# A change to a kernel

A Trainium2 kernel in raw Bass. Each change is traced through the code before it is run; then its result is given, and at the end why.

## The inputs

From the reference program:

~~~python
kernel_name = 'mk_xattn_ffn_d2_seqx_r8_838e70'
~~~

The reference program's inputs, by name, type and shape:

~~~text
x: float32 [128, 64, 128]
ctx_1024: float32 [128, 64, 128]
L0_xattn_igate_w: float32 [8, 384]
L0_xattn_igate_b: float32 [8]
L0_xattn_fgate_w: float32 [8, 384]
L0_xattn_fgate_b: float32 [8]
L0_xattn_ln_scale: float32 [128]
L0_ffn_router_w: float32 [8, 128]
L0_ffn_experts_bias: float32 [8]
L0_ffn_w1: float32 [8, 128, 256]
L0_ffn_w3: float32 [8, 128, 256]
L0_ffn_w2: float32 [8, 256, 128]
L0_ffn_sw1: float32 [1, 128, 256]
L0_ffn_sw3: float32 [1, 128, 256]
L0_ffn_sw2: float32 [1, 256, 128]
L1_xattn_Wq: float32 [128, 128]
L1_xattn_bq: float32 [128]
L1_xattn_Wk: float32 [128, 128]
L1_xattn_bk: float32 [128]
L1_xattn_Wv: float32 [128, 128]
L1_xattn_bv: float32 [128]
L1_xattn_Wp: float32 [128, 128]
L1_xattn_bp: float32 [128]
L1_ffn_w1: float32 [8, 128, 352]
L1_ffn_w3: float32 [8, 128, 352]
L1_ffn_w2: float32 [8, 352, 128]
~~~

## The kernel

This version passes the check below. Parts that the changes do not touch are left out, as marked.

~~~python
from contextlib import ExitStack
import numpy as np
import concourse.bass as bass
from concourse import mybir
F32 = mybir.dt.float32
BF16 = mybir.dt.bfloat16
F16 = mybir.dt.float16
U32 = mybir.dt.uint32
ACT = mybir.ActivationFunctionType
ALU = mybir.AluOpType
AX = mybir.AxisListType
B, S, D = 128, 64, 128
TOKENS = B * S
P = 128
TILES = 4
GROUP = TILES * P
GB = GROUP // S
GROUPS = TOKENS // GROUP
PAIRS = B // 2
LN_EPS = 1e-5
# ... lines 21 to 31 left out
E0, HID0 = 8, 256
# ... lines 33 to 42 left out
ONE = 1
SLOT_TILES = 2 * TOKENS // GROUP + E0 - 1
REGION = TOKENS + GROUP
# ... lines 46 to 49 left out
class Steps:
    def __init__(self, eng, sem):
        self.eng, self.sem, self.base, self.n = eng, sem, 0, 0
# ... lines 53 to 58 left out
class Semaphores:
    def __init__(self):
        self.rooms, self.named = {}, {}
    def clear(self, sp, phase):
        for sem in self.named[phase]:
# ... lines 64 to 66 left out
class Room:
    def __init__(self, nc, ctx, sems, phase):
        self.nc, self.ctx, self.phase, self.all_sems, self.from_zero = nc, ctx, phase, [], []
        self.sems = sems.rooms.setdefault(phase, ExitStack())
        sems.named[phase] = self.all_sems
    def sb(self, name, shape, dt=F32):
        return self.ctx.enter_context(self.nc.sbuf_tensor(f"{self.phase}_{name}", shape, dt))
    def ps(self, name, shape):
        return self.ctx.enter_context(self.nc.psum_tensor(f"{self.phase}_{name}", shape, F32))
    def sem(self, name):
        self.all_sems.append(self.sems.enter_context(self.nc.semaphore(f"{self.phase}_{name}")))
        return self.all_sems[-1]
    def pool_dma_sem(self, name):
        sem = self.sem(name)
        self.from_zero.append(sem)
        return sem
    def start_at_one(self, sp):
        for sem in self.all_sems:
            if sem not in self.from_zero:
                sp.sem_inc(sem, ONE)
    def sem2(self, name):
        return [self.sem(f"{name}{k}") for k in range(2)]
# ... lines 89 to 92 left out
class SplitWeights:
    def __init__(self, nc, ctx, sems):
        r = self.room = Room(nc, ctx, sems, "split")
        N = UNITS0 * HID0
        self.names = ("w1", "w3", "w2")
        self.table = r.sb("table", [P, UNITS0, 6, HID0], F16)
        self.hi, self.lo = ([self.table[:, :, 2 * w + part, :] for w in range(3)] for part in range(2))
        self.tops, self.top = r.sb("tops", [P, 3]), r.sb("top", [P, 2])
        self.one, self.scales = r.sb("one", [1, 2]), r.sb("scales", [1, 4])
        self.ones, self.all, self.square = r.sb("ones", [1, P]), r.sb("all", [P, 4]), r.sb("square", [P, 1])
        self.unscale, self.to_hidden, self.y_unscale = (r.sb(n, [P, 1]) for n in ("unscale", "to_hidden", "y_unscale"))
        self.half, self.minus_half = r.sb("half", [P, 1]), r.sb("minus_half", [P, 1])
        self.ident = r.sb("ident", [P, P])
        self.loaded, self.step = r.sem("loaded"), r.sem("step")
        self.fed = r.sem("fed")
# ... lines 108 to 110 left out
    def load(self, sp, a):
        sp.dma_start(self.ident[:, :], a["ident"]).then_inc(self.loaded, 16)
        for w, name in enumerate(self.names):
            sp.dma_start(self.raw[w][:, :], a[name].rearrange("d e f -> d (e f)")).then_inc(self.loaded, 16)
# ... lines 115 to 159 left out
class HeadBuffers:
    def __init__(self, nc, ctx, sems):
        r = self.room = Room(nc, ctx, sems, "heads")
        self.vheads = [r.sb(f"vheads{k}", [P, GB, HP1, 2, VW1]) for k in range(3)]
# ... lines 164 to 171 left out
class LayerNorm:
    def __init__(self, r):
        self.sums = [r.sb(f"sums{k}", [P, TILES, 6]) for k in range(2)]
        self.mv = [r.sb(f"mv{k}", [P, TILES, 2]) for k in range(2)]
        self.rstd = [r.sb(f"rstd{k}", [P, TILES]) for k in range(2)]
        self.shifted = [r.sb(f"shifted{k}", [P, TILES]) for k in range(2)]
        self.power = r.sb("power", [P, TILES])
        self.shifted_done, self.sums_done = r.sem("shifted_done"), r.sem("sums_done")
        self.var_done, self.rstd_done = r.sem("var_done"), r.sem("rstd_done")
    def statistics(self, v, n, k, x):
        for t in range(TILES):
            ins = v.bn_stats(self.sums[k][:, t, :], x[:, t, :])
        ins.then_inc(self.sums_done, 1)
        v.wait_ge(self.sums_done, ONE + n + 1)
        apart(v)
        for t in range(TILES):
            ins = v.bn_aggr(self.mv[k][:, t, :], self.sums[k][:, t, :])
        ins.then_inc(self.var_done, 1)
    def apply(self, v, n, k, x, y):
        v.wait_ge(self.rstd_done, ONE + n + 1)
        for t in range(TILES):
            ins = v.tensor_scalar(y[:, t, :], x[:, t, :], self.mv[k][:, t, 0:1], self.rstd[k][:, t:t + 1],
                                  ALU.subtract, ALU.mult)
        return ins
    def power_const(self, pool):
        pool.memset(self.power[:, :], -0.5).then_inc(self.shifted_done, 1)
    def root(self, pool, n, k):
        pool.wait_ge(self.var_done, ONE + n + 1)
        pool.wait_ge(self.rstd_done, ONE + n)
        apart(pool)
        pool.tensor_scalar(self.shifted[k][:, :], self.mv[k][:, :, 1], LN_EPS, None, ALU.add).then_inc(self.shifted_done, 1)
        pool.wait_ge(self.shifted_done, ONE + n + 2)
        pool.tensor_tensor(self.rstd[k][:, :], self.shifted[k][:, :], self.power[:, :], ALU.pow).then_inc(self.rstd_done, 1)
    def roots(self, pool, groups):
        self.power_const(pool)
        with pool.Fori(0, groups // 2) as j:
            for k in range(2):
                self.root(pool, 2 * j + k, k)
# ... lines 210 to 231 left out
def whole(t):
    return t[(slice(None),) * len(t.shape)]
def tiles_of(dram, g):
    return dram[bass.ds(g * GROUP, GROUP), :].rearrange("(t p) d -> p t d", p=P)
class Early:
    def __init__(self, nc, ctx):
        buf = lambda name, shape: ctx.enter_context(nc.sbuf_tensor(f"early_{name}", shape, F32))
        self.xnT, self.ctxT = buf("xnT", [D, TOKENS]), buf("ctxT", [D, TOKENS])
        self.floor = buf("floor", [P, PAIRS, H0])
def phase_gates(nc, sems, a, s, res, early, heads, split):
    with ExitStack() as ctx:
        r = Room(nc, ctx, sems, "gates")
        ident = r.sb("ident", [P, P])
        wq, wk, wv, wkv = (r.sb(n, [D, 2 * H0]) for n in ("wq", "wk", "wv", "wkv"))
        bias = r.sb("bias", [2 * H0, 1])
        xn = [r.sb(f"xn{k}", [P, TILES, D]) for k in range(2)]
        rows = [r.sb(f"rows{k}", [2 * H0, GROUP]) for k in range(2)]
        ln = LayerNorm(r)
        psT = [r.ps(f"psT{k}", [P, GROUP]) for k in range(2)]
        psG = [r.ps(f"psG{k}", [P, GROUP]) for k in range(2)]
        const_in, blank = r.sem("const_in"), r.sem("blank")
        x_in, ctx_in = [r.sem(f"x_in{g}") for g in range(GROUPS)], [r.sem(f"ctx_in{g}") for g in range(GROUPS)]
        xn_done, turned, summed = r.sem("xn_done"), r.sem("turned"), r.sem("summed")
        xnT_done, rows_done, rows_stored = r.sem("xnT_done"), r.sem("rows_done"), r.sem2("rows_stored")
        consts = ((ident, "ident"), (wq, "gate_wq"), (wk, "gate_wk"), (wv, "gate_wv"), (bias, "gate_b"))
# ... lines 257 to 259 left out
        def group(g):
            return slice(g * TILES, (g + 1) * TILES)
        @block.sync
        def _(sp):
            r.start_at_one(sp)
            split.room.start_at_one(sp)
            def load_x(g):
                sp.dma_start(res.x[:, group(g), :], a["x"][tokens(g), :].rearrange("(t p) d -> p t d", p=P)).then_inc(x_in[g], 16)
            load_x(0)
            for dst, src in consts:
                sp.dma_start(dst[:, :], a[src]).then_inc(const_in, 16)
            load_x(1)
            for g in range(GROUPS):
                sp.dma_start(early.ctxT[:, tokens(g)], a["ctxT"][:, tokens(g)]).then_inc(ctx_in[g], 16)
# ... lines 274 to 283 left out
        def _(v):
            def statistics(g):
                v.wait_ge(x_in[g], ONE + 16)
                ln.statistics(v, g, g % 2, res.x[:, group(g), :])
            def normalise(g):
                if g >= 2:
                    v.wait_ge(turned, ONE + g - 1)
                ln.apply(v, g, g % 2, res.x[:, group(g), :], xn[g % 2]).then_inc(xn_done, 1)
            statistics(0)
            v.wait_ge(const_in, ONE + 16 * len(consts))
            v.tensor_tensor(wkv[:, :], wk[:, :], wv[:, :], ALU.add).then_inc(const_in, 1)
# ... lines 295 to 300 left out
        def _(pe):
            def turn(g):
                pe.wait_ge(xn_done, ONE + g + 1)
# ... lines 304 to 308 left out
            pe.wait_ge(const_in, ONE + 16 * len(consts) + 1)
            turn(0)
            for g in range(GROUPS):
# ... lines 312 to 318 left out
                pe.matmul(psG[g % 2][0:2 * H0, :], wq[:, :], early.xnT[:, tokens(g)], start=False, stop=True).then_inc(summed, 1)
        @block.scalar
        def _(act):
            def xnT_out(g):
                act.wait_ge(turned, ONE + g + 1)
                act.activation(early.xnT[:, tokens(g)], psT[g % 2][:, :], ACT.Copy).then_inc(xnT_done, 1)
            act.wait_ge(const_in, ONE + 16 * len(consts))
            xnT_out(0)
            for g in range(GROUPS):
# ... lines 328 to 332 left out
                act.activation(rows[g % 2][:, :], psG[g % 2][0:2 * H0, :], ACT.Identity, bias=bias[:, 0:1]).then_inc(rows_done, 1)
# ... lines 334 to 338 left out
def phase_decay(nc, sems, a, s, split, early):
    N = H0 * S
    with ExitStack() as ctx:
        r = Room(nc, ctx, sems, "decay")
        ident = r.sb("ident", [P, P])
# ... lines 344 to 352 left out
        gates_in, const_in = r.sem("gates_in"), r.sem("const_in")
# ... lines 354 to 358 left out
        def _(sp):
            sems.clear(sp, "gates")
            r.start_at_one(sp)
            sp.dma_start(gates[:, :], s["gates"].rearrange("b h t -> b (h t)")).then_inc(gates_in, 16)
            sp.dma_start(keep[:, :], a["scan_keep"]).then_inc(const_in, 16)
            sp.dma_start(drop[:, :], a["scan_drop"]).then_inc(const_in, 16)
            sp.dma_start(ident[:, :], a["ident"]).then_inc(const_in, 16)
# ... lines 366 to 372 left out
        def _(v):
            step = Steps(v, dve_step)
            v.wait_ge(gates_in, ONE + 16)
            v.scalar_tensor_tensor(out=t1[:, :], in0=fg, scalar=-1.0, in1=fg, op0=ALU.mult, op1=ALU.max).then_inc(dve_done, 1)
            v.wait_ge(act_step, ONE + 1)
            v.tensor_scalar(t3[:, :], t2[:, :], 1.0, None, ALU.add).then_inc(dve_done, 1)
            v.wait_ge(const_in, ONE + 48)
# ... lines 380 to 383 left out
            def part(whole, parts, n, done):
                v.tensor_copy(parts[:, n, :], whole[:, :]).then_inc(done, 1)
# ... lines 386 to 393 left out
            v.tensor_tensor(neg_max[:, :], neg_peak[:, :], cs[:, :], ALU.subtract).then_inc(dve_done, 1)
# ... lines 395 to 400 left out
        def _(act):
# ... lines 402 to 412 left out
            act.activation(early.floor[:, :, :], psE[:, :].rearrange("p (h i) -> p i h", h=H0), ACT.Exp)
            split.prepare_scalar(act)
            act.wait_ge(a_stored, ONE + 16 * 2 * NSPLIT)
        @block.tensor
        def _(pe):
            pe.wait_ge(const_in, ONE + 48)
            pe.wait_ge(dve_done, ONE + 3)
            for h in range(H0):
                for b2 in range(2):
                    ins = pe.matmul(psE[b2 * S:(b2 + 1) * S, h * PAIRS:(h + 1) * PAIRS], neg_max[:, h * S:(h + 1) * S],
                                    ident[:, b2::2], start=True, stop=True)
            ins.then_inc(turned, 1)
            split.prepare_tensor(pe, psW)
def phase_mlstm(nc, sems, a, s, early, res):
    N = H0 * S
    with ExitStack() as ctx:
        r = Room(nc, ctx, sems, "mlstm")
        ln_scale, qmask, kmask = r.sb("ln_scale", [P, D]), r.sb("qmask", [D, HP0]), r.sb("kmask", [D, 2])
        vmask = r.sb("vmask", [P, 2])
        keys = [r.sb(f"keys{k}", [D, GB, 2, S]) for k in range(2)]
# ... lines 433 to 442 left out
        ln = LayerNorm(r)
# ... lines 444 to 447 left out
        const_in, blank = r.sem("const_in"), r.sem("blank")
        a_in, m_in, packed_in = r.sem2("a_in"), r.sem2("m_in"), r.sem2("packed_in")
        queries_done, keys_done, vals_done = r.sem("queries"), r.sem("keys"), r.sem("vals")
# ... lines 451 to 456 stand in the diff
        def group(g):
            return slice(g * TILES, (g + 1) * TILES)
        @block.sync
        def _(sp):
            sems.clear(sp, "decay")
            r.start_at_one(sp)
            for k in range(2):
                sp.dma_start(dk[k][:, :], a["decay_keys"].bitcast(BF16)).then_inc(const_in, 16)
                sp.dma_start(dq[k][:, :, :], a["decay_queries"].bitcast(BF16)).then_inc(const_in, 16)
            for dst, src in ((qmask, "qmask0"), (kmask, "kmask0"), (vmask, "vmask0"), (ln_scale, "ln_scale")):
                sp.dma_start(dst[:, :], a[src]).then_inc(const_in, 16)
            def load_values(g):
# ... lines 469 to 479 left out
            sp.wait_ge(const_in, ONE + 16 * 8)
            for g in range(GROUPS):
                load_decay(g)
                if g >= 2:
                    load_values(g)
        @block.gpsimd
        def _(pool):
            def ones():
                pool.wait_ge(const_in, ONE + 16 * 8)
                for k in range(2):
# ... lines 490 to 492 left out
            def build(g):
# ... lines 494 to 496 left out
                for n in range(2):
                    ins = pool.tensor_scalar(vals[g % 2][:, :, n, 0:DH0], packed[g % 2][:, :, :], vmask[:, n:n + 1], None, ALU.mult)
                ins.then_inc(vals_done, 1)
            def begin(g):
                k = g % 2
                ln.root(pool, g, k)
                if g >= 2:
                    pool.wait_ge(y_done, ONE + g - 1)
                pool.tensor_scalar(minus[k][:, :], ln.mv[k][:, :, 0], -1.0, None, ALU.mult).then_inc(minus_done, 1)
                pool.wait_ge(minus_done, ONE + g + 1)
                pool.wait_ge(ln.rstd_done, ONE + g + 1)
                pool.tensor_tensor(start[k][:, :], minus[k][:, :], ln.rstd[k][:, :], ALU.mult).then_inc(start_done, 1)
            def finish(g):
                k = g % 2
                pool.wait_ge(y_done, ONE + g + 1)
                pool.tensor_tensor(y[k][:, :, :], y[k][:, :, :], ln_scale[:, :].unsqueeze(1).to_broadcast([P, TILES, D]),
                                   ALU.mult).then_inc(ys_done, 1)
                pool.wait_ge(ys_done, ONE + g + 1)
                pool.tensor_tensor(res.x[:, group(g), :], res.x[:, group(g), :], y[k][:, :, :], ALU.add).then_inc(tail_done, 1)
# ... lines 516 to 567 left out
        def _(act):
# ... lines 569 to 589 left out
            def normalise(g):
# ... lines 591 to 593 left out
                if g >= 2:
                    act.wait_ge(tail_done, ONE + g - 1)
# ... lines 596 to 599 left out
            act.wait_ge(const_in, ONE + 16 * 8)
# ... lines 601 to 619 left out
        def _(v):
            steps = Steps(v, norm_step)
            def weigh(g, i):
# ... lines 623 to 627 left out
                v.scalar_tensor_tensor(out=cT[c][:, :], in0=psS[c][:, :], scalar=float(DH0) ** -0.5,
                                       in1=decay[c][:, :], op0=ALU.mult, op1=ALU.mult).then_inc(cT_done, 1)
            def divide(g):
# ... lines 631 to 635 left out
                least = [early.floor[:, g * TILES + 2 * i:g * TILES + 2 * i + 2, :] for i in range(2)]
                for i in range(2):
                    ins = v.scalar_tensor_tensor(out=norm[:, halves[i], :], in0=sums[i], scalar=-1.0,
                                                 in1=least[i], op0=ALU.mult, op1=ALU.max)
# ... lines 640 to 643 left out
                steps(v.tensor_scalar(norm[:, :, :], norm[:, :, :], CELL_EPS, None, ALU.add))
# ... lines 645 to 647 left out
                for i in range(2):
                    iv = inv[:, halves[i], :].rearrange("p t h -> p (t h)").unsqueeze(2).to_broadcast([P, 2 * H0, DH0])
                    ins = v.tensor_tensor(h[k][:, halves[i], :].rearrange("p t (h w) -> p (t h) w", h=H0),
                                          flat[i][:, :, 0:DH0], iv, ALU.mult)
# ... lines 652 to 657 stand in the diff
                if g:
# ... lines 659 to 671 stand in the diff
    NB, NW = 5, 4
    with ExitStack() as ctx:
        r = Room(nc, ctx, sems, "moe")
        ident = r.sb("ident", [P, P])
        router, bias, iota = r.sb("router", [D, E0]), r.sb("bias", [P, E0]), r.sb("iota", [P, E0])
        earlier, every = r.sb("earlier", [P, P], BF16), r.sb("every", [P, P], BF16)
        region, steps512 = r.sb("region", [P, T4]), r.sb("steps512", [P, GROUPS])
        order, ones8 = r.sb("order", [P, SLOT_TILES]), r.sb("ones8", [P, E0])
        xn = [r.sb(f"xn{k}", [P, TILES, D]) for k in range(4)]
# ... lines 681 to 687 stand in the diff
        shift, moved = r.sb("shift", [P, E0]), r.sb("moved", [P, GROUPS * TILES, 2])
        either = [r.sb(f"either{k}", [P, TILES, E0], BF16) for k in range(2)]
        before_ = [r.sb(f"before{k}", [P, E0], BF16) for k in range(2)]
# ... lines 691 to 694 left out
        count, full = r.sb("count", [P, E0]), r.sb("full", [P, E0, GROUPS])
        tiles, ends = r.sb("tiles", [P, E0]), r.sb("ends", [P, E0])
        past, past_tiles = r.sb("past", [P, SLOT_TILES, E0]), r.sb("past_tiles", [P, SLOT_TILES, E0])
        owner, begun = r.sb("owner", [P, SLOT_TILES]), r.sb("begun", [P, SLOT_TILES])
        offset, first_row = r.sb("offset", [P, SLOT_TILES]), r.sb("first_row", [P, SLOT_TILES])
        rows, owners = r.sb("rows", [P, SLOT_TILES], U32), r.sb("owners", [P, SLOT_TILES], U32)
        tails, region8 = r.sb("tails", [P, E0], U32), r.sb("region8", [P, E0])
        act_g = [r.sb(f"act_g{c}", [P, GROUP]) for c in range(CH0)]
        hid = [[r.sb(f"hid{u}{c}", [P, GROUP]) for c in range(CH0)] for u in range(2)]
        h_hi = [[r.sb(f"h_hi{u}{c}", [P, GROUP], F16) for c in range(CH0)] for u in range(3)]
        h_lo = [[r.sb(f"h_lo{u}{c}", [P, GROUP], F16) for c in range(CH0)] for u in range(3)]
        wt = [r.sb(f"wt{k}", [P, 6, HID0], F16) for k in range(NW)]
        xs = [r.sb(f"xs{k}", [P, TILES, D]) for k in range(NB)]
        y = [r.sb(f"y{k}", [P, TILES, D]) for k in range(3)]
        psT, psR, psK = r.ps("psT", [P, GROUP]), r.ps("psR", [P, 512]), r.ps("psK", [P, 512])
        psG = [r.ps(f"psG{c}", [P, GROUP]) for c in range(CH0)]
        psU = [r.ps(f"psU{c}", [P, GROUP]) for c in range(CH0)]
        psY = r.ps("psY", [P, TILES, D])
        const_in, w_done = r.sem("const_in"), r.sem("w")
        blank_done, tails_done, tails_in = r.sem("blank"), r.sem("tails"), r.sem("tails_in")
        xn_done, turned, x_hi_done, x_lo_done = r.sem("xn"), r.sem("turned"), r.sem("x_hi"), r.sem("x_lo")
        routed, either_done, counted, placed = r.sem("routed"), r.sem("either"), r.sem("counted"), r.sem("placed")
        scattered = [r.pool_dma_sem(f"scattered{q}") for q in range(4)]
        up_done, silu_done, h_done = r.sem("up"), r.sem("silu"), r.sem2("h")
        hi_done, lo_done, y_done, added = r.sem2("hi"), r.sem2("lo"), r.sem("y"), r.sem("added")
        front_step, gap_done, tanh_done, map_done = r.sem("front_step"), r.sem("gap"), r.sem("tanh"), r.sem("map")
        xs_in = [r.sem(f"xs_in{k}") for k in range(NB)]
        y_out = [r.sem(f"y_out{k}") for k in range(3)]
        consts = ((ident, a["ident"]), (router, a["router"]), (bias, a["router_b"]), (iota, a["iota"]),
                  (earlier, a["earlier"].bitcast(BF16)), (every, a["every"].bitcast(BF16)), (region, a["region"]),
                  (region8, a["region8"]), (steps512, a["steps512"]), (order, a["order"]), (ones8, a["ones8"]))
        block = ctx.enter_context(nc.Block())
        def group(g):
            return slice(g * TILES, (g + 1) * TILES)
        @block.sync
        def _(sp):
            r.start_at_one(sp)
            for dst, src in consts:
                sp.dma_start(whole(dst), src).then_inc(const_in, 16)
            sp.wait_ge(blank_done, ONE + 1)
            sp.dma_start(s["xs"][E0 * REGION:SLOT_ROWS, :].rearrange("(p t) d -> p t d", p=P), y[0][:, :, :]).then_inc(tails_in, 16)
            sp.wait_ge(tails_done, ONE + 1)
            for e in range(E0):
                tail = sp.value_load(tails[0:1, e:e + 1], min_val=0, max_val=E0 * REGION - GROUP)
                sp.dma_start(s["xs"][bass.ds(tail, GROUP), :].rearrange("(p t) d -> p t d", p=P), y[0][:, :, :]).then_inc(tails_in, 16)
# ... lines 740 to 743 left out
            def load(j):
                b, u = j % NB, GROUPS + j
                row = sp.value_load(rows[0:1, j:j + 1], min_val=0, max_val=E0 * REGION)
                if j >= NB:
                    sp.wait_ge(turned, ONE + u - NB + 1)
                sp.dma_start(xs[b][:, :, :], s["xs"][bass.ds(row, GROUP), :].rearrange(
                    "(p t) d -> p t d", p=P)).then_inc(xs_in[b], 16)
# ... lines 751 to 756 left out
            for j in range(SLOT_TILES):
                if j + 4 < SLOT_TILES:
                    load(j + 4)
                store(j)
            for b in range(3):
                sp.wait_ge(y_out[b], ONE + 16 * len(range(b, SLOT_TILES, 3)))
        @block.gpsimd
        def _(pool):
            def scatter(g):
                pool.wait_ge(placed, ONE + g + 1)
                for t in range(TILES):
                    for n in range(2):
                        at = res.row[:, g * TILES + t, n:n + 1]
                        pool.indirect_dma_start(out=s["xs"], out_offset=bass.IndirectOffsetOnAxis(ap=at, axis=0),
                                                in_=xn[g % 4][:, t, :], in_offset=None).then_inc(scattered[g % 4], 16)
            def low_part(u):
                for c in range(CH0):
# ... lines 774 to 786 stand in the diff
        @block.tensor
        def _(pe):
            def turn(u):
                j = u - GROUPS
                if j < 0:
                    pe.wait_ge(xn_done, ONE + u + 1)
# ... lines 793 to 795 left out
                for t in range(TILES):
                    src = xn[u % 4] if j < 0 else xs[j % NB]
                    ins = pe.transpose(psT[:, t * P:(t + 1) * P], src[:, t, :], ident[:, :])
# ... lines 799 to 815 left out
            def total():
                pe.wait_ge(either_done, ONE + GROUPS + 1)
                pe.wait_ge(placed, ONE + GROUPS)
                pe.matmul(psK[:, 0:E0], every[:, :], before_[GROUPS % 2][:, :], start=True, stop=True).then_inc(counted, 1)
# ... lines 820 to 828 left out
            def up(u):
                pe.wait_ge(x_lo_done, ONE + u + 1)
                if u >= GROUPS:
                    pe.wait_ge(w_done, ONE + u - GROUPS + 1)
# ... lines 833 to 839 left out
            def down(u):
# ... lines 841 to 843 left out
                for t in range(TILES):
                    cols = slice(t * P, (t + 1) * P)
                    for c in range(CH0):
                        hi, lo = h_hi[u % 3][c][:, cols], h_lo[u % 3][c][:, cols]
                        pe.matmul(psY[:, t, :], hi, down_weights(u, 0, c), start=(c == 0), stop=False)
                        pe.matmul(psY[:, t, :], hi, down_weights(u, 1, c), start=False, stop=False)
                        ins = pe.matmul(psY[:, t, :], lo, down_weights(u, 0, c), start=False, stop=(c == CH0 - 1))
                ins.then_inc(y_done, 1)
            pe.wait_ge(const_in, ONE + 16 * len(consts))
            turn(0)
            route(0)
            for g in range(GROUPS):
                if g + 1 < GROUPS:
                    turn(g + 1)
                up(g)
# ... lines 859 to 876 left out
        def _(act):
# ... lines 878 to 886 left out
            def gate(u, c):
                act.wait_ge(up_done, ONE + CH0 * u + c + 1)
                act.wait_ge(h_done[c], ONE + u)
                act.activation(act_g[c][:, :], psG[c][:, :], ACT.Silu, scale=sw.unscale[:, 0:1]).then_inc(silu_done, 1)
# ... lines 891 to 914 left out
                gate(u, 1)
                high_part(u, 0)
            high_part(UNITS - 1, 1)
# ... lines 918 to 929 stand in the diff
                                       op0=ALU.mult, op1=ALU.subtract).then_inc(x_lo_done, 1)
            def choose(g):
                k = g % 2
                v.wait_ge(routed, ONE + g + 1)
                step(v.tensor_tensor(logits[:, :, :], psR[:, 0:T4].rearrange("p (t e) -> p t e", t=TILES),
                                     bias[:, :].unsqueeze(1).to_broadcast([P, TILES, E0]), ALU.add))
# ... lines 936 to 938 left out
                v.tensor_tensor(gap[:, group(g)], top[:, :, 0], top[:, :, 1], ALU.subtract).then_inc(gap_done, 1)
# ... lines 940 to 943 left out
                step(v.tensor_tensor(chosen[:, group(g), :, :], wheref[:, :, :].unsqueeze(3).to_broadcast([P, TILES, 2, E0]),
                                     iota[:, :].unsqueeze(1).unsqueeze(1).to_broadcast([P, TILES, 2, E0]), ALU.is_equal))
                if g >= 2:
                    v.wait_ge(counted, ONE + g - 1)
                v.tensor_tensor(either[k][:, :, :], chosen[:, group(g), 0, :], chosen[:, group(g), 1, :], ALU.add).then_inc(either_done, 1)
# ... lines 949 to 955 left out
            def place_(g):
# ... lines 957 to 963 left out
                v.tensor_copy(res.row[:, group(g), :], place[:, group(g), :]).then_inc(placed, 1)
            def gated(u, c):
# ... lines 966 to 968 left out
                v.scalar_tensor_tensor(out=hid[u % 2][c][:, :], in0=psU[c][:, :], scalar=sw.to_hidden[:, 0:1],
                                       in1=act_g[c][:, :], op0=ALU.mult, op1=ALU.mult).then_inc(h_done[c], 1)
            def low_part(u):
                for c in range(CH0):
                    v.wait_ge(hi_done[c], ONE + u + 1)
                    v.tensor_tensor(h_lo[u % 3][c][:, :], hid[u % 2][c][:, :], h_hi[u % 3][c][:, :],
                                    ALU.subtract).then_inc(lo_done[c], 1)
            def add(g):
                v.wait_ge(y_done, ONE + g + 1)
                v.scalar_tensor_tensor(out=res.x[:, group(g), :], in0=psY[:, :, :], scalar=sw.y_unscale[:, 0:1],
                                       in1=res.x[:, group(g), :], op0=ALU.mult, op1=ALU.add).then_inc(added, 1)
            def y_out_(u):
# ... lines 981 to 984 left out
                v.tensor_scalar(y[j % 3][:, :, :], psY[:, :, :], sw.y_unscale[:, 0:1], None, ALU.mult).then_inc(added, 1)
            def weights_of(j):
                owner_of = v.value_load(owners[0:1, j:j + 1], min_val=0, max_val=E0)
                v.tensor_copy(wt[j % NW][:, :, :], sw.table[:, bass.ds(owner_of, 1), :, :].rearrange(
                    "p e w h -> p (e w) h")).then_inc(w_done, 1)
            def map_tiles():
                v.wait_ge(counted, ONE + GROUPS + 1)
                step(v.tensor_copy(count[:, :], psK[:, 0:E0]))
                v.tensor_tensor(tails[:, :], count[:, :], region8[:, :], ALU.add).then_inc(tails_done, 1)
# ... lines 994 to 1002 left out
                step(v.tensor_reduce(begun[:, :], past_tiles[:, :, :], AX.X, ALU.add))
                step(v.tensor_tensor(offset[:, :], order[:, :], begun[:, :], ALU.subtract))
                step(v.tensor_scalar(offset[:, :], offset[:, :], float(GROUP), None, ALU.mult))
                step(v.scalar_tensor_tensor(out=first_row[:, :], in0=owner[:, :], scalar=float(REGION), in1=offset[:, :],
                                            op0=ALU.mult, op1=ALU.add))
                v.tensor_copy(owners[:, :], owner[:, :])
                v.tensor_scalar(rows[:, :], first_row[:, :], float(E0 * REGION), None, ALU.min).then_inc(map_done, 1)
                step(v.tensor_tensor(shift[:, :], ends[:, :], tiles[:, :], ALU.subtract))
                step(v.scalar_tensor_tensor(out=shift[:, :], in0=shift[:, :], scalar=float(GROUP), in1=region8[:, :],
                                            op0=ALU.mult, op1=ALU.subtract))
                step(v.tensor_tensor(chosen[:, :, :, :].rearrange("p g n e -> p (g n) e"),
                                     chosen[:, :, :, :].rearrange("p g n e -> p (g n) e"),
                                     shift[:, :].unsqueeze(1).to_broadcast([P, GROUPS * TILES * 2, E0]), ALU.mult))
                step(v.tensor_reduce(moved[:, :, :], chosen[:, :, :, :], AX.X, ALU.add))
                step(v.tensor_tensor(res.slot[:, :, :], place[:, :, :], moved[:, :, :], ALU.add))
            def shares():
                v.wait_ge(tanh_done, ONE + 1)
# ... lines 1020 to 1030 stand in the diff
            for g in range(GROUPS):
                if g + 1 < GROUPS:
                    low_x(g + 1)
                gated(g, 0)
# ... lines 1035 to 1042 stand in the diff
                    step(ins)
                    choose(g + 1)
                else:
                    ins.then_inc(either_done, 1)
                low_part(g)
                if g >= 2:
                    add(g - 2)
            map_tiles()
            add(GROUPS - 2)
            add(GROUPS - 1)
# ... lines 1053 to 1069 left out
def phase_attention(nc, sems, a, s, hb, res, ffn):
    HN, HM, HR = 2, 4, 2
    RH = D // HR
    with ExitStack() as ctx:
        r = Room(nc, ctx, sems, "attn")
        ident, identb = r.sb("ident", [P, P]), r.sb("identb", [P, P], BF16)
# ... lines 1076 to 1078 left out
        qbias, kbias, bias = r.sb("qbias", [D, HN]), r.sb("kbias", [D, HM]), r.sb("bias", [P, D])
# ... lines 1080 to 1082 left out
        xn, xnT = r.sb("xn", [P, TILES, D]), r.sb("xnT", [D, GROUP])
        ln = LayerNorm(r)
# ... lines 1085 to 1097 left out
        const_in, const_step = r.sem("const_in"), r.sem("const_step")
        ctx_in, stored = [r.sem(f"ctx_in{n}") for n in range(len(CTX_PARTS) - 1)], r.sem2("stored")
        picks_in = [r.pool_dma_sem(f"picks_in{k}") for k in range(2)]
        sum_step, x_done, xn_done, xb_done = r.sem("sum_step"), r.sem("x"), r.sem("xn"), r.sem("xb")
# ... lines 1102 to 1108 left out
        consts = tuple((t, a[n]) for t, n in (
# ... lines 1110 to 1113 left out
        def group(g):
            return slice(g * TILES, (g + 1) * TILES)
# ... lines 1116 to 1118 left out
        def _(sp):
            r.start_at_one(sp)
            ffn.room.start_at_one(sp)
            def load(n):
                part = slice(CTX_PARTS[n] * GROUP, CTX_PARTS[n + 1] * GROUP)
                sp.dma_start(ctxT[:, part], a["ctxT"][:, part]).then_inc(ctx_in[n], 16)
# ... lines 1125 to 1128 left out
            for dst, src in consts:
                sp.dma_start(whole(dst), src).then_inc(const_in, 16)
            for n in range(1, len(CTX_PARTS) - 1):
                load(n)
            for g in range(GROUPS):
                store(g)
                if g == GROUPS // 2:
                    sp.dma_start(ffn.ident[:, :], a["ident"]).then_inc(ffn.const_in, 16)
# ... lines 1137 to 1144 left out
        def _(pool):
# ... lines 1146 to 1153 left out
            def add_bias(g):
                pool.wait_ge(xn_done, ONE + g + 1)
                pool.tensor_tensor(res.x[:, group(g), :], res.x[:, group(g), :], bias[:, :].unsqueeze(1).to_broadcast([P, TILES, D]),
                                   ALU.add).then_inc(xb_done, 1)
# ... lines 1158 to 1171 left out
        def _(pe):
# ... lines 1173 to 1176 left out
            def turn(g):
                pe.wait_ge(xn_done, ONE + g + 1)
# ... lines 1179 to 1251 left out
            pe.wait_ge(const_in, ONE + 16 * len(consts))
# ... lines 1253 to 1291 left out
        def _(act):
            def k_out(g):
# ... lines 1294 to 1296 left out
                for m in range(HM):
                    ins = act.activation(keys[g % 3][:, :, m, :], psF[:, :].rearrange("p (b t) -> p b t", b=GB), ACT.Identity,
                                         bias=kbias[:, m:m + 1], scale=kmask[:, m:m + 1])
# ... lines 1300 to 1303 left out
            def q_out(g):
# ... lines 1305 to 1307 left out
                for n in range(HN):
                    ins = act.activation(queries[g % 3][:, :, n, :], psF[:, :].rearrange("p (b t) -> p b t", b=GB), ACT.Identity,
                                         bias=qbias[:, n:n + 1], scale=qmask[:, n:n + 1])
# ... lines 1311 to 1351 left out
        def _(v):
# ... lines 1353 to 1364 left out
            def statistics(g):
                v.wait_ge(x_done, ONE + g + 1)
                ln.statistics(v, g, g % 2, res.x[:, group(g), :])
# ... lines 1368 to 1387 left out
            def heads_out(g, i):
# ... lines 1389 to 1395 left out
                v.tensor_tensor(heads[:, i, :].rearrange("p (h w) -> p h w", w=DH1), o[:, :, 0:DH1],
                                inv[i % 2][:, :].unsqueeze(2).to_broadcast([P, H1, DH1]), ALU.mult).then_inc(heads_done, 1)
            def out_(g):
# ... lines 1399 to 1402 left out
                v.tensor_tensor(out[g % 2][:, :, :], psB[:, :].rearrange("p (t d) -> p t d", t=TILES), res.x[:, group(g), :],
                                ALU.add).then_inc(out_done, 1)
            v.wait_ge(const_in, ONE + 16 * len(consts))
            for n in range(HN):
                v.tensor_tensor(qbias[:, n:n + 1], bq[:, :], qmask[:, n:n + 1], ALU.mult).then_inc(const_step, 1)
            for m in range(HM):
                v.tensor_tensor(kbias[:, m:m + 1], bk[:, :], kmask[:, m:m + 1], ALU.mult).then_inc(const_step, 1)
            v.wait_ge(const_step, ONE + 7)
            v.tensor_tensor(bias[:, :], psB[:, 0:D], bp[:, :], ALU.add).then_inc(const_step, 1)
# ... lines 1412 to 1454 left out
class Ffn:
    def __init__(self, nc, ctx, sems):
        NC = len(CHUNKS1)
        r = self.room = Room(nc, ctx, sems, "ffn")
        self.ident = r.sb("ident", [P, P])
        self.w1 = [r.sb(f"w1{w}", [D, FF1]) for w in range(3)]
        self.w3 = [r.sb(f"w3{w}", [D, FF1]) for w in range(3)]
        self.w2 = [r.sb(f"w2{w}", [P, NC, D]) for w in range(3)]
        self.x = [r.sb(f"x{q}", [P, TILES, D]) for q in range(4)]
        self.xn = r.sb("xn", [P, TILES, D])
        self.ln = LayerNorm(r)
        self.const_in, self.w_in, self.x_in = r.sem("const_in"), [r.sem(f"w_in{w}") for w in range(3)], [r.sem(f"x_in{q}") for q in range(4)]
        self.xn_done, self.turned, self.xnT_done = r.sem("xn"), r.sem("turned"), r.sem("xnT")
        self.up_done, self.silu_done, self.h_done = r.sem("up"), r.sem("silu"), r.sem("h")
        self.y_done, self.out_done, self.stored = r.sem("y"), r.sem("out"), r.sem2("stored")
    def load(self, sp, s, p):
        for h in range(2):
            sp.dma_start(self.x[p % 4][h * S:(h + 1) * S, :, :], unit_rows(s["x3"], p, h)).then_inc(self.x_in[p % 4], 16)
    def load_weights(self, sp, a, e):
        w = e % 3
        for dst, src in ((self.w1, "f1"), (self.w3, "f3")):
            sp.dma_start(dst[w][:, :], a[src][e]).then_inc(self.w_in[w], 16)
        sp.dma_start(self.w2[w][:, :, :], a["f2"][e]).then_inc(self.w_in[w], 16)
    def statistics(self, v, p):
        v.wait_ge(self.x_in[p % 4], ONE + 32 * (p // 4 + 1))
        self.ln.statistics(v, p, p % 2, self.x[p % 4])
    def normalise(self, v, p):
        if p:
            v.wait_ge(self.turned, ONE + p)
        self.ln.apply(v, p, p % 2, self.x[p % 4], self.xn).then_inc(self.xn_done, 1)
def phase_ffn(nc, sems, a, s, early, x3_stored):
    UNITS = 2 * E1
    NC = len(CHUNKS1)
    with ExitStack() as ctx:
        r = Room(nc, ctx, sems, "ffn_rest")
        ln, w1, w3, w2, x, xn = early.ln, early.w1, early.w3, early.w2, early.x, early.xn
# ... lines 1491 to 1527 left out
        def _(pe):
            def turn(p):
                pe.wait_ge(early.xn_done, ONE + p + 1)
# ... lines 1531 to 1533 left out
                ins.then_inc(early.turned, 1)
# ... lines 1535 to 1550 left out
            pe.wait_ge(early.const_in, ONE + 16)
            turn(0)
            for p in range(UNITS):
                e = FFN_ORDER[p] // 2
                pe.wait_ge(early.w_in[e % 3], ONE + 48 * (e // 3 + 1))
# ... lines 1556 to 1565 left out
        def _(act):
            def xnT_out(p):
                act.wait_ge(early.turned, ONE + p + 1)
# ... lines 1569 to 1585 left out
        def _(v):
            def gated(p, c):
# ... lines 1588 to 1591 left out
                v.tensor_tensor(hT[p % 2][c][0:m, :], act_g[c][0:m, :], psU[c][0:m, :], ALU.mult).then_inc(h_done, 1)
            def out_(p):
# ... lines 1594 to 1596 left out
                v.tensor_tensor(out[p % 2][:, :, :], psY[:, :, :], x[p % 4][:, :, :], ALU.add).then_inc(out_done, 1)
            for p in range(UNITS):
# ... lines 1599 to 1605 left out
                if p + 2 < UNITS:
                    early.statistics(v, p + 2)
            out_(UNITS - 1)
SCRATCH = {
# ... lines 1610 to 1613 left out
    "ys": ([SLOT_TILES * GROUP, D], F32),
    "x3": ([TOKENS, D], F32),
}
def build(nc, a, out):
    s = {n: nc.dram_tensor(f"scratch_{n}", shape, dt).ap() for n, (shape, dt) in SCRATCH.items()}
    s["out"] = out
    sems = Semaphores()
    with ExitStack() as shared:
        res = Routing(nc, shared)
        heads = HeadBuffers(nc, shared, sems)
        with ExitStack() as weights:
            split = SplitWeights(nc, weights, sems)
            with ExitStack() as start:
                early = Early(nc, start)
                with ExitStack() as raw:
                    split.hold_raw(raw)
                    phase_gates(nc, sems, a, s, res, early, heads, split)
                    phase_decay(nc, sems, a, s, split, early)
                    sems.free("gates")
                phase_mlstm(nc, sems, a, s, early, res)
                sems.free("decay")
            phase_moe(nc, sems, a, s, split, res)
        ffn = Ffn(nc, shared, sems)
        x3_stored = phase_attention(nc, sems, a, s, heads, res, ffn)
        phase_ffn(nc, sems, a, s, ffn, x3_stored)
    for phase in list(sems.rooms):
        sems.free(phase)
def bf16_bits(constant):
    return (constant.view(np.uint32) >> 16).astype(np.uint16)
def layouts(i):
    i = {n: np.asarray(v) for n, v in i.items()}
    ctx = i["ctx_1024"].reshape(TOKENS, D)
# ... lines 1646 to 1648 left out
    units = lambda w, sw: np.concatenate([i[w], i[sw]], 0)
    values = ctx.reshape(B, S, HP0, 2, DH0).transpose(3, 1, 0, 2, 4)
# ... lines 1651 to 1668 left out
    return {
# ... lines 1670 to 1688 left out
        "region": rows(np.tile(np.arange(E0, dtype=np.float32) * REGION, TILES)),
# ... lines 1690 to 1716 left out
~~~

## The check

Each version is built for the chip and then run in the instruction-level simulator with its race detector on. The run must end, and the outputs must be finite and agree with the reference within bounds. A version can fail by a data race, a semaphore race, a deadlock, NaN or inf, wrong values, a read of memory that it has not written, or a refusal by the build. The simulator fills memory that was never written with NaN and refuses most reads of bytes that still belong to an earlier tile.

## Change 1, to the kernel above

~~~diff
--- before.py
+++ after.py
@@ -451,6 +451,7 @@
         arg_done, qk_done, decay_done, cT_done = r.sem("arg"), r.sem("qk"), r.sem("decay"), r.sem("cT")
         values_done, norm_step, h_done = r.sem("values"), r.sem("norm_step"), r.sem("h")
         minus_done, start_done, y_done, ys_done, tail_done = r.sem("minus"), r.sem("start"), r.sem("y"), r.sem("ys"), r.sem("tail")
+        next_sums, next_step = r.sb("next_sums", [P, TILES, 6]), r.sem("next_step")
         block = ctx.enter_context(nc.Block())
         def tokens(g):
             return slice(g * GROUP, (g + 1) * GROUP)
@@ -652,6 +653,16 @@
                 ins.then_inc(h_done, 1)
                 v.wait_ge(h_done, ONE + g + 1)
                 ln.statistics(v, g, k, h[k])
+            def next_statistics(g):
+                v.wait_ge(tail_done, ONE + g + 1)
+                v.wait_ge(next_step, ONE + 2 * g)
+                for t in range(TILES):
+                    ins = v.bn_stats(next_sums[:, t, :], res.x[:, g * TILES + t, :])
+                ins.then_inc(next_step, 1)
+                v.wait_ge(next_step, ONE + 2 * g + 1)
+                for t in range(TILES):
+                    ins = v.bn_aggr(res.mv[:, g * TILES + t, :], next_sums[:, t, :])
+                ins.then_inc(next_step, 1)
             for g in range(GROUPS):
                 weigh(g, 0)
                 weigh(g, 1)
@@ -659,13 +670,18 @@
                     divide(g - 1)
                 weigh(g, 2)
                 weigh(g, 3)
+                if g >= 3:
+                    next_statistics(g - 3)
             divide(GROUPS - 1)
+            for g in range(GROUPS - 3, GROUPS):
+                next_statistics(g)
 class Routing:
     def __init__(self, nc, ctx):
         self.x = ctx.enter_context(nc.sbuf_tensor("res_x", [P, GROUPS * TILES, D], F32))
         self.row = ctx.enter_context(nc.sbuf_tensor("res_row", [P, GROUPS * TILES, 2], U32))
         self.slot = ctx.enter_context(nc.sbuf_tensor("res_slot", [P, GROUPS * TILES, 2], U32))
         self.cw = ctx.enter_context(nc.sbuf_tensor("res_cw", [P, GROUPS * TILES, 2], F32))
+        self.mv = ctx.enter_context(nc.sbuf_tensor("res_mv", [P, GROUPS * TILES, 2], F32))
 def phase_moe(nc, sems, a, s, sw, res):
     T4 = TILES * E0
     UNITS = GROUPS + SLOT_TILES
@@ -681,7 +697,8 @@
         xnT = [r.sb(f"xnT{k}", [D, GROUP]) for k in range(2)]
         x_hi = [r.sb(f"x_hi{k}", [D, GROUP], F16) for k in range(2)]
         x_lo = [r.sb(f"x_lo{k}", [D, GROUP], F16) for k in range(2)]
-        ln = LayerNorm(r)
+        shifted, power, rstd = (r.sb(n, [P, GROUPS * TILES]) for n in ("shifted", "power", "rstd"))
+        root_step, rstd_done = r.sem("root_step"), r.sem("rstd")
         logits, top = r.sb("logits", [P, TILES, E0]), r.sb("top", [P, TILES, 8])
         where, wheref = r.sb("where", [P, TILES, 8], U32), r.sb("wheref", [P, TILES, 2])
         chosen = r.sb("chosen", [P, GROUPS * TILES, 2, E0])
@@ -774,13 +791,13 @@
                     pool.wait_ge(hi_done[c], ONE + u + 1)
                     pool.tensor_tensor(h_lo[u % 3][c][:, :], hid[u % 2][c][:, :], h_hi[u % 3][c][:, :],
                                        ALU.subtract).then_inc(lo_done[c], 1)
+            pool.wait_ge(const_in, ONE + 16)
+            pool.memset(power[:, :], -0.5).then_inc(root_step, 1)
+            pool.tensor_scalar(shifted[:, :], res.mv[:, :, 1], LN_EPS, None, ALU.add).then_inc(root_step, 1)
+            pool.wait_ge(root_step, ONE + 2)
+            pool.tensor_tensor(rstd[:, :], shifted[:, :], power[:, :], ALU.pow).then_inc(rstd_done, 1)
             pool.memset(y[0][:, :, :], 0.0).then_inc(blank_done, 1)
-            ln.power_const(pool)
-            for g in range(3):
-                ln.root(pool, g, g % 2)
             for g in range(GROUPS):
-                if g + 3 < GROUPS:
-                    ln.root(pool, g + 3, (g + 3) % 2)
                 scatter(g)
             for u in range(GROUPS, UNITS):
                 low_part(u)
@@ -918,12 +935,14 @@
         @block.vector
         def _(v):
             step = Steps(v, front_step)
-            def statistics(g):
-                ln.statistics(v, g, g % 2, res.x[:, group(g), :])
             def normalise(g):
                 if g >= 4:
                     v.wait_ge(scattered[g % 4], 16 * 2 * TILES * (g // 4))
-                ln.apply(v, g, g % 2, res.x[:, group(g), :], xn[g % 4]).then_inc(xn_done, 1)
+                for t in range(TILES):
+                    i = g * TILES + t
+                    ins = v.tensor_scalar(xn[g % 4][:, t, :], res.x[:, i, :], res.mv[:, i, 0:1], rstd[:, i:i + 1],
+                                          ALU.subtract, ALU.mult)
+                ins.then_inc(xn_done, 1)
             def low_x(u):
                 v.wait_ge(x_hi_done, ONE + u + 1)
                 v.scalar_tensor_tensor(out=x_lo[u % 2][:, :], in0=psT[:, :], scalar=X_SCALE, in1=x_hi[u % 2][:, :],
@@ -1020,11 +1039,9 @@
                 v.tensor_scalar(res.cw[:, :, 0], tanh[:, :], 0.5, 0.5, ALU.mult, ALU.add)
                 step(v.tensor_scalar(res.cw[:, :, 1], tanh[:, :], -0.5, 0.5, ALU.mult, ALU.add))
             step(v.memset(before_[0][:, :], 0.0))
-            statistics(0)
+            v.wait_ge(rstd_done, ONE + 1)
             normalise(0)
-            statistics(1)
             normalise(1)
-            statistics(2)
             low_x(0)
             v.wait_ge(const_in, ONE + 16 * len(consts))
             choose(0)
@@ -1035,8 +1052,6 @@
                 gated(g, 1)
                 if g + 2 < GROUPS:
                     normalise(g + 2)
-                if g + 3 < GROUPS:
-                    statistics(g + 3)
                 place_(g)
                 ins = carry(g)
                 if g + 1 < GROUPS:
~~~

### Trace

1. The hunks, in diff order.
 - mlstm setup: new SBUF `next_sums` [P, 4, 6] and semaphore `next_step` in room "mlstm".
 - mlstm vector: new `next_statistics(g)`, which reads `res.x`, writes `next_sums` and `res.mv`, waits on `tail_done` and `next_step`, and increments `next_step`.
 - mlstm vector loop: calls for `g - 3` from g = 3, then the last three groups after `divide(GROUPS - 1)`.
 - `Routing`: new `res.mv` [P, 64, 2] F32.
 - moe setup: `LayerNorm(r)` removed; `shifted`, `power`, `rstd` [P, 64] and semaphores `root_step`, `rstd_done` added.
 - moe gpsimd: one wait on `const_in`, then memset, add and pow over all 64 columns; the `ln.root` calls are removed.
 - moe vector: `statistics` removed; `normalise` reads `res.mv` and `rstd`; `statistics(0..2)` becomes one wait on `rstd_done`; the later `statistics(g + 3)` is dropped.

2. Sizes. TOKENS = 128*64 = 8192, GROUP = 512, GROUPS = 16, so GROUPS*TILES = 64. `res.mv` takes 512 bytes per partition and `next_sums` 96. The moe tiles take 3*256 = 768 bytes, in place of LayerNorm's 2*96 + 2*32 + 2*16 + 2*16 + 16 = 336. Growth is below 1 KiB in any phase; no full total can be formed. Mlstm gains one semaphore; moe drops four (`shifted_done`, `sums_done`, `var_done`, `rstd_done`) and adds two.

3. Does `next_step` count right? It starts at ONE through `start_at_one`, since `r.sem` places it in `all_sems`. For g = 0 the first wait is ONE + 0, `bn_stats` makes it ONE + 1, the second wait is ONE + 1, and `bn_aggr` makes it ONE + 2. For g = 7 the waits are ONE + 14 and ONE + 15, and for g = 15 ONE + 30 and ONE + 31. Only the vector engine adds to it after the start, one increment between successive waits. The increments sit on the last of four instructions in an in-order queue; the Trainium skill's PSUM page calls the VectorE queue strict FIFO and says engine-attached updates fire on completion. The RAW on `next_sums` closes at `v.wait_ge(next_step, ONE + 2 * g + 1)`, and the WAR by the next group at `v.wait_ge(next_step, ONE + 2 * g)`.

4. Is `res.x` final when `bn_stats` reads it? Pool's `finish(g)` ends with `res.x += y` and `.then_inc(tail_done, 1)`. The wait `tail_done >= ONE + g + 1` covers group g: g = 0 needs 2, g = 15 needs 17, and the counter reaches 17. Each group is updated once, so nothing rewrites the slice later in the phase.

5. Can that wait deadlock? At vector trip g = 3, `next_statistics(0)` needs `finish(0)`, which needs `y_done` for group 0. That needs the scalar `normalise(0)`, fed by `begin(0)` after `divide(0)`. `divide(0)` ran at trip 1, ahead on the same queue. At trip 15, group 12 needs `divide(12)`, run at trip 13. The tail asks for 13, 14 and 15 after `divide(15)`. Pool's exact interleaving of `begin`, `build` and `finish` is left out; with two intervening groups the printed lines show no cycle.

6. Operand legality and indices. `bn_aggr` writes `res.mv[:, g * TILES + t, :]`, two values in SBUF, with g*4+t from 0 to 63, so all 64 columns are written before moe. The order mean, variance matches the later uses `res.mv[:, i, 0:1]` and `res.mv[:, :, 1]`. In moe, Pool's new memset, add and pow read and write SBUF only. `power` and `shifted` are written under those names before the `pow`, and `pool.wait_ge(root_step, ONE + 2)` waits for both increments plus the initial one: 3 is the full total. That also puts a wait between these dependent Pool instructions.

7. Is mlstm's last `bn_aggr` ordered before Pool's moe read of `res.mv`? Each phase has its own `nc.Block()`. The earlier moe code began with vector `statistics(0)` reading `res.x`, last written by Pool in mlstm, with no printed wait in moe. The ordering across the block boundary therefore already carries a cross-engine dependency of this kind, and the printed lines add no exception for `res.mv`.

8. Moe normalise. `v.wait_ge(rstd_done, ONE + 1)` waits for the single `pow` over all 64 columns. Later `normalise(g + 2)` calls need no further wait, because `rstd` is never rewritten. The xn reuse wait `scattered[g % 4] >= 16 * 2 * TILES * (g // 4)` is kept: g = 4 waits 128, which is all eight scatters of group 0. `add(g - 2)` changes `res.x` of group g - 2 behind its wait on `y_done`, and PE raises `y_done` for that group only after its own wait on the group's `xn_done`, which that normalise raises. The removed `ln` waits go with the removed blocks.

9. The new first Pool line is `pool.wait_ge(const_in, ONE + 16)`. What increments `const_in` in moe? SP does `start_at_one`, then `for dst, src in consts: sp.dma_start(whole(dst), src).then_inc(const_in, 16)`. The tuple has eleven entries: ident, router, bias, iota, earlier, every, region, region8, steps512, order, ones8. There is no wait between the issues, so up to eleven DMAs are in flight on one semaphore, taking it to ONE + 176.

10. Which increment satisfies ONE + 16? The DMA page of the Trainium skill says completion is not FIFO per issuing engine, and that with DMAs sharing a semaphore a threshold can be met by a later DMA's engine completions before the earlier DMA has landed. So 17 may be reached by `ident`, by `router`, or by a mix of several. The wait identifies no particular transfer.

11. Is it harmless because Pool reads no constant next? Pool's following instructions touch `power`, `res.mv`, `shifted` and `rstd`, none of them a const tile. Data is therefore not corrupted: no wrong values or NaN follow. The wait itself is still one that different increments can meet, which is what a semaphore-race check tests.

12. Do other printed waits take a partial total from concurrent DMAs? Moe's PE and vector wait for `ONE + 16 * len(consts)`; mlstm waits for `ONE + 16 * 8`, which is 4 + 4 DMAs; decay waits for `ONE + 48`, all three. Loads consumed one at a time have their own semaphores, as with `x_in{g}` and `ctx_in{g}`, or are reused after a wait, as with `xs_in[b]`. None of these totals can be met by a subset, so the new wait is the only printed one below the full sum of DMAs in flight.

13. Weighing. The statistics move, its counts, the `res.mv` hand-over and the single root all close. The fault that stands is `pool.wait_ge(const_in, ONE + 16)` against eleven unordered +16 increments. It is Pool's first wait in moe and is present on every schedule. The forecast is a semaphore race reported there; the remaining doubt is whether the detector treats transfers issued from one queue as ordered.

Verdict before the run: it fails with a semaphore race (chance of passing: 17 in 100).

### Result

The version failed with a semaphore race.

~~~text
SemaphoreRace: Pool (I-4672) waits for semaphore $188 moe_const_in >= 17, which can be met by SP (I-3841) (incremented it to 1), SP (I-3876) (incremented it to 17) and also by SP (I-3841) (incremented it to 1), SP (I-3881) (incremented it to 97): on hardware the wait may pass after either.
~~~

## Trying a fix

Steps 9 and 10 found it: Pool I-4672 is `pool.wait_ge(const_in, ONE + 16)`, threshold 17, in `moe_const_in` $188. After I-3841 makes it 1, SP's I-3876 or I-3881 can each supply the increment. The wait must count all eleven loads, 177.

~~~diff
--- before.py
+++ after.py
@@ -792,5 +792,5 @@
                     pool.tensor_tensor(h_lo[u % 3][c][:, :], hid[u % 2][c][:, :], h_hi[u % 3][c][:, :],
                                        ALU.subtract).then_inc(lo_done[c], 1)
-            pool.wait_ge(const_in, ONE + 16)
+            pool.wait_ge(const_in, ONE + 16 * len(consts))
             pool.memset(power[:, :], -0.5).then_inc(root_step, 1)
             pool.tensor_scalar(shifted[:, :], res.mv[:, :, 1], LN_EPS, None, ALU.add).then_inc(root_step, 1)
~~~

The wait now needs 177, the sum of the start and all eleven loads, so no subset can meet it. SP issues those loads before waiting for `blank_done`, so no cycle appears. No counter or allocation changes. The remaining risk is the hand-over of `res.mv` from the last `bn_aggr` to Pool: it rests on the block boundary, whose code is not printed, and an earlier stop may have hidden a race there. Chance of passing: 86 in 100.

The patched version passed the check.

The run confirms that a wait for the full sum closes the race, and it shows no fault in the `res.mv` hand-over; the patched version was not run on a chip. The patch adds more order than needed: Pool's next lines read no loaded constant, so "The wait must count all eleven loads" is too strong. By the printed code, dropping the wait would remove this race as well; that was not run. Given up is the overlap of Pool's roots and `y[0]` memset with those loads.

## Why change 1 failed

For a wait for at least a count that only DMAs in flight can meet, an increment that it did not count is safe only if ordered after the wait or after the increments counted. The loads here are neither: SP issues all eleven without a wait on Pool, and by the DMA page cited in step 10 they need not complete in issue order. Before the change, the printed moe waits on `const_in` took the full sum and Pool's printed lines had none. By the code, a chip would compute the same values; none was run.

The trace in hindsight. Steps 9 and 10 decided it, and they hold. Step 11 rightly found that no data depends on the wait.

The failing run settles step 13's doubt for this wait: the detector does treat the increments of these loads, issued from one queue, as unordered.

The patched version keeps the rest of change 1, so its pass agrees with the counts of steps 3 and 6 and with step 5, which rested on Pool's left-out interleaving. Step 7 rested on an ordering between blocks that no printed line shows. The pass agrees with it, but the kept wait on `const_in` is not what supplies it: only SP's start and loads raise that semaphore in the printed moe lines, none of which waits for the last `bn_aggr`.

To carry over. When a wait is added on a semaphore that several DMAs in flight share, check that each increment it does not count is ordered after the wait or after the increments it counts; where neither order holds, as between these loads, the threshold has to be the full sum. Check also what the waiting engine reads next, since a wait that guards nothing can still be a semaphore race.
